# A change to a kernel

A Trainium2 kernel in raw Bass. Each change is traced through the code before it is run; then its result is given, and at the end why.

## The inputs

From the reference program:

~~~python
kernel_name = 'mk_adj_seq_d1_adj_r2_26f61b'
~~~

The reference program's inputs, by name, type and shape:

~~~text
x: float32 [4096, 256]
adj: int32 [4096, 4096]
L0_gnn_Wq: float32 [256, 256]
L0_gnn_bq: float32 [256]
L0_gnn_Wk: float32 [256, 256]
L0_gnn_bk: float32 [256]
L0_gnn_Wv: float32 [256, 256]
L0_gnn_bv: float32 [256]
L0_gnn_Wo: float32 [256, 256]
L0_gnn_bo: float32 [256]
L0_gnn_W1: float32 [1024, 256]
L0_gnn_b1: float32 [1024]
L0_gnn_W2: float32 [256, 1024]
L0_gnn_b2: float32 [256]
L0_gnn_ln1_g: float32 [256]
L0_gnn_ln1_b: float32 [256]
L0_gnn_ln2_g: float32 [256]
L0_gnn_ln2_b: float32 [256]
~~~

## The kernel

This version passes the check below. Parts that the changes do not touch are left out, as marked.

~~~python
from contextlib import ExitStack
import concourse.bass as bass
from concourse import mybir
# ... lines 4 to 10 stand in the diff
P = 128
N = 4096
D = 256
HEADS = 8
DK = D // HEADS
FF = 1024
EPS = 1e-5
TILES = N // P
GROUP = 4
GROUPS = TILES // GROUP
KC = D // P
FC = FF // P
SCALE = 1.0 / float(DK) ** 0.5
NEG = -1.0e9
MISSING = -1.0e30
BANK = 512
BANKS = 8
FOUND = 8
EDGES = [[0, 27, 94, 203, 353, 543, 774, 1047, 1360, 1713, 2108, 2544, 3020, 3537, N],
         [0, 448, 1792, N], [0, 448, 1792, N], [0, 1024, N]] + [[0, 1024, N]] * 4 + [[0, N]] * (TILES - 8)
ROOM = [16] + [8] * (TILES - 1)
CHUNKS = [1] + [2] * 7 + [3] * 8 + [3, 2, 2, 2] * 4
NSEG = [len(e) - 1 for e in EDGES]
NCH = [NSEG[t] * CHUNKS[t] for t in range(TILES)]
# ... lines 35 to 45 stand in the diff
class At:
    def __init__(self, g, j, g0):
        self.g = g + j // GROUP if j >= GROUP else g
        self.j = j % GROUP
        self.g0 = g0 + j // GROUP
        self.rep = GROUP * self.g0 + self.j
        self.par = self.rep % 2
# ... lines 53 to 66 left out
    def next(self):
        return At(self.g, self.j + 1, self.g0)
def build(nc, x, xT, adj, wqkvT, bq, bk, bqkv, woT, bo, w1T, b1, w2T, b2, g1, be1, g2, be2, out):
    with ExitStack() as ctx:
        def sb(name, shape, dt=F32):
            return ctx.enter_context(nc.sbuf_tensor(name, shape, dt))
        def sem(name):
            return ctx.enter_context(nc.semaphore(name))
        def flat(ap):
            return ap.rearrange("p a b -> p (a b)")
        ps = ctx.enter_context(nc.psum_tensor("ps", [P, BANKS, BANK], F32))
        QE, SMALL, ELL, POST, ME, ACC = 0, 2, 3, 4, 6, 7
        wqkv = sb("wqkv", [P, KC, 3 * D])
        wo = sb("wo", [P, KC, D])
        w1 = sb("w1", [P, KC, FF])
        w2 = sb("w2", [P, FC, D])
        bias_qkv = sb("bias_qkv", [P, 3 * D])
# ... lines 84 to 86 left out
        rows = {n: sb("row_" + n, [P, D]) for n in ("bo", "b2", "g1", "be1", "g2", "be2")}
        ident = sb("ident", [P, P])
        not_ident = sb("not_ident", [P, P])
        before = sb("before", [P, P])
# ... lines 91 to 99 left out
        q_all = sb("q_all", [P, TILES, D])
        kv_dram = nc.dram_tensor("kv_table", (N, 2 * D), F32, kind="Internal").ap()
        kv_self = [sb(f"kv_self{i}", [P, 2 * D]) for i in range(2)]
# ... lines 103 to 113 left out
        MOST = [max(NCH[i::2]) for i in range(2)]
# ... lines 115 to 117 left out
        spread = sb("spread", [P, REST * FOUND * HEADS])
        slot_hot = [sb(f"slot_hot{i}", [P, MOST[i] * (16 if i == 0 else 8)]) for i in range(2)]
        slot_of = [sb(f"slot_of{i}", [P, MOST[i]]) for i in range(2)]
# ... lines 121 to 134 stand in the diff
        recip = sb("recip", [P, HEADS])
        flag = sb("flag", [P, 1], I32)
        flag_f = sb("flag_f", [P, 1])
# ... lines 138 to 145 stand in the diff
        s_kv_out = [sem("s_kv_out0"), sem("s_kv_out1")]
        adj_loaded = [sem("adj_loaded0"), sem("adj_loaded1")]
        diag_clear = sem("diag_clear")
# ... lines 149 to 166 left out
        product_ready = sem("product_ready")
# ... lines 168 to 175 left out
        top_all_ready = sem("top_all_ready")
        me_ps = sem("me_ps")
        below_ready = sem("below_ready")
        probs_ready = sem("probs_ready")
        weighted = sem("weighted")
        acc_ps = sem("acc_ps")
# ... lines 182 to 196 left out
        post = {"g": GROUP, **views, **post_signals("p_")}
        ff_flat = flat(post_buffers["ffT"][:])
        xbuf = ff_flat[:, 0:2 * KC * GROUP * P].rearrange("p (b k n) -> p b k n", b=2, k=KC)
        words = NCH[0] * ROOM[0] * HEADS
        spread_of = [ff_flat[:, 0:words], spread[:]]
        rt_of = [ff_flat[:, words:words + NCH[0] * P].rearrange("p (c n) -> p c n", n=P), rt[0][:], rt[1][:]]
        lots = words + NCH[0] * P
        picked_of = [ff_flat[:, lots:lots + NCH[0] * ROOM[0]], picked[:]]
        absent_of = [ff_flat[:, lots + NCH[0] * ROOM[0]:lots + 2 * NCH[0] * ROOM[0]], absent[:]]
# ... lines 206 to 217 stand in the diff
        gstat = sb("gstat", [P, 4])
        gpost = {"g": 1, **{n: (v[:, 0:1] if n in ("ctx", "x", "h1", "stats", "mv", "rstd") else v) for n, v in views.items()},
                 **post_signals("g_")}
        gpost["ctxT"] = post_buffers["ctxT"][:, :, 0:P]
        gpost["ffT"] = post_buffers["ffT"][:, :, 0:P]
        (s_gx, s_gkt_ps, s_gkt, s_gadj, s_gmask, s_gdiag, s_gxq, s_gqt_ps, s_gqt, s_gscores, s_gmasked, s_gmax, s_gnm,
# ... lines 224 to 230 stand in the diff
        x_rows = x.rearrange("(t p) d -> p t d", p=P)
        out_rows = out.rearrange("(t p) d -> p t d", p=P)
        xT_cols = xT.rearrange("(k p) n -> p k n", p=P)
        def wait(eng, s, value):
            if not isinstance(value, int) or value > 0:
                eng.wait_ge(s, value)
        def unit_range(q):
            return q.total(U_AT)
        def per_unit(table, q, u):
            at = unit_range(q) + u
            return table[:, bass.ds(at, 1)] if not isinstance(at, int) else table[:, at:at + 1]
        def lists(q, u):
            if q.rep == 0:
# ... lines 244 to 249 stand in the diff
            a = adj_buf[q.par]
            cols = EDGES[q.rep]
            dve.wait_ge(adj_loaded[q.par], (q.g * 2 + q.j // 2 + 1) * 16)
            diag = a[:, bass.ds(q.t * P, P)] if not isinstance(q.t, int) else a[:, q.t * P:(q.t + 1) * P]
            wait(dve, extracted, q.t)
            nc.vector.tensor_tensor(diag, diag, not_ident[:], ALU.mult).then_inc(diag_clear, 1)
# ... lines 256 to 284 left out
        def count_act(act, q):
            act.wait_ge(diag_clear, q.t + 1)
            wait(act, counted, q.t)
            for u in range(q.nseg):
                lo, hi = EDGES[q.rep][u], EDGES[q.rep][u + 1]
                last = nc.scalar.activation(counted_out[:, lo:hi], adj_buf[q.par][:, lo:hi], ACT.Copy,
                                            accum_out=per_unit(counts, q, u))
            last.then_inc(counted, 1)
# ... lines 293 to 337 left out
        def distance_act(act, q):
            wait(act, me_ps, q.t - 1)
            if q.rep == 0:
                act.wait_ge(s_qkv_ps, TILES)
            act.wait_ge(starts_ready, q.g + 1)
            for u in range(q.nseg):
                w = q.per * P
                last = nc.scalar.activation(flat(rt_of[buf(q)])[:, u * w:(u + 1) * w], edge_no[:, 0:w], ACT.Abs,
                                            bias=per_unit(neg_mid, q, u))
            last.then_inc(distance, 1)
        def rt_dve(dve, q):
            dve.wait_ge(distance, q.t + 1)
            for u in range(q.nseg):
                w = q.per * P
                part = flat(rt_of[buf(q)])[:, u * w:(u + 1) * w]
                last = nc.vector.tensor_scalar(part, part, per_unit(half, q, u), None, ALU.is_le)
            last.then_inc(rt_ready, 1)
        def lists_pe(pe, q, prefixes):
            pe.wait_ge(rt_ready, q.t + 1)
            pe.wait_ge(starts_ready, prefixes)
            wait(pe, onehot_ready, q.t)
            w = q.room + 2
            for c in range(q.nch):
                last = nc.tensor.matmul(ps[:, SMALL, c * w:(c + 1) * w], rt_of[buf(q)][:, c, :], lists(q, c // q.per),
                                        start=True, stop=True)
            last.then_inc(lists_ps, 1)
        def hot(q):
            return slot_hot[q.par][:, 0:q.nch * q.room].rearrange("p (c k) -> p c k", k=q.room)
        def cols_dve(dve, q):
# ... lines 367 to 370 left out
            nc.vector.tensor_tensor(slots.rearrange("p (u c) -> p u c", c=q.per),
                                    edge_col[:, 0:q.per].unsqueeze(1).to_broadcast([P, q.nseg, q.per]),
                                    at[:, :, q.room].rearrange("p (u c) -> p u c", c=q.per), ALU.subtract).then_inc(slots_ready, 1)
            nc.vector.tensor_copy(row_of[q.par][:, 0:q.nch], at[:, :, q.room + 1])
            dve.wait_ge(slots_ready, q.t + 1)
            nc.vector.tensor_tensor(hot(q), slot_no[:, 0:q.room].unsqueeze(1).to_broadcast([P, q.nch, q.room]),
                                    slots.unsqueeze(2).to_broadcast([P, q.nch, q.room]), ALU.is_equal).then_inc(hot_ready, 1)
            dve.wait_ge(hot_ready, q.t + 1)
            wait(dve, cols_ready, q.t)
# ... lines 380 to 398 stand in the diff
            wait(act, acc_ps, q.t - 1)
            rows_at = bass.ds(q.t * P, P) if not isinstance(q.t, int) else slice(q.t * P, (q.t + 1) * P)
            act.dma_start(kv_self[q.par][:], kv_dram[rows_at, :]).then_inc(self_loaded[q.par], 16)
        def q_tile(q):
            return q_all[:, bass.ds(q.t, 1), :] if not isinstance(q.t, int) else q_all[:, q.t:q.t + 1, :]
        def fills(q):
# ... lines 405 to 411 stand in the diff
                    last = nc.tensor.matmul(ps[:, bank, c * D:(c + 1) * D], rt_of[buf(q)][:, c0 + c, :], flat(q_tile(q)),
                                            start=True, stop=True)
                last.then_inc(qe_ps, 1)
        def scores_dve(dve, q):
            dve.wait_ge(gathered[q.par], (q.total(G_AT) + q.nch) * 16)
            for bank, c0, n, place, number in fills(q):
# ... lines 418 to 442 stand in the diff
            pe.wait_ge(onehot_ready, q.t + 1)
            w = q.room * HEADS
            for u in range(q.nseg):
                for c in range(q.per):
                    k = u * q.per + c
                    bank, off = ELL + u * w // BANK, u * w % BANK
                    last = nc.tensor.matmul(ps[:, bank, off:off + w], onehot_of[buf(q)][:, k, :],
                                            spread_of[1 if q.rep else 0][:, k * w:(k + 1) * w], start=(c == 0), stop=(c == q.per - 1))
            last.then_inc(ell_ps, 1)
        def top_dve(dve, q):
            wait(dve, ell_masked, q.t)
            for u in range(q.nseg):
                last = nc.vector.tensor_scalar(absent_of[1 if q.rep else 0][:, u * q.room:(u + 1) * q.room], slot_no[:, 0:q.room], per_unit(counts, q, u), MISSING,
                                               ALU.is_ge, ALU.mult)
            last.then_inc(absent_ready, 1)
            dve.wait_ge(absent_ready, q.t + 1)
            dve.wait_ge(ell_ps, q.t + 1)
            k = q.nseg * q.room
            masked = spread_of[1 if q.rep else 0][:, 0:k * HEADS]
            src = flat(ps[:, ELL:ELL + (k * HEADS + BANK - 1) // BANK, :])[:, 0:k * HEADS]
            nc.vector.tensor_tensor(masked.rearrange("p (k h) -> p k h", h=HEADS), src.rearrange("p (k h) -> p k h", h=HEADS),
                                    absent_of[1 if q.rep else 0][:, 0:k].unsqueeze(2).to_broadcast([P, k, HEADS]), ALU.add).then_inc(ell_masked, 1)
# ... lines 465 to 488 stand in the diff
            last.then_inc(weighted, 1)
        def sum_pe(pe, q):
            pe.wait_ge(weighted, q.t + 1)
# ... lines 492 to 498 stand in the diff
            wait(dve, ctx_ready, q.t)
            nc.vector.reciprocal(recip[:], ps[:, ACC, 0:HEADS]).then_inc(recip_ready, 1)
            dve.wait_ge(recip_ready, q.t + 1)
            if q.j == 0:
                wait(dve, post["ctxT_ps"], q.g)
            nc.vector.tensor_tensor(post["ctx"][:, q.j, :].rearrange("p (h d) -> p h d", d=DK),
                                    ps[:, ACC, HEADS:HEADS + D].rearrange("p (h d) -> p h d", d=DK),
                                    recip[:].unsqueeze(2).to_broadcast([P, HEADS, DK]), ALU.mult).then_inc(ctx_ready, 1)
# ... lines 507 to 509 left out
        def post_store(sp, q, n, t):
            sp.wait_ge(q["final"], n + 1)
# ... lines 512 to 519 left out
        def post_pe_ctx(pe, q, n, bank, ctx_sem, ctx_value):
            pe.wait_ge(ctx_sem, ctx_value)
            wait(pe, q["res2"], n)
            transposed(pe, q["ctx"], q["g"], bank, q["ctxT_ps"])
        def post_pe_attn(pe, q, n, bank):
            pe.wait_ge(q["ctxT_done"], n + 1)
# ... lines 526 to 530 left out
        def post_pe_h1(pe, q, n, bank):
            pe.wait_ge(q["h1_done"], n + 1)
            transposed(pe, q["h1"], q["g"], bank, q["h1T_ps"])
        def post_pe_ff(pe, q, n, bank, fs):
            for f in fs:
                if f == 0:
                    pe.wait_ge(q["h1T"], n + 1)
                if f >= 2:
                    pe.wait_ge(q["ff"], n * FC + f - 1)
                for k in range(KC):
                    last = nc.tensor.matmul(ps[:, bank + f % 2, 0:q["g"] * P], w1[:, k, f * P:(f + 1) * P], q["ctxT"][:, k, :],
                                            start=(k == 0), stop=(k == KC - 1))
                last.then_inc(q["ff_ps"], 1)
        def post_pe_out(pe, q, n, bank, js):
            for j in js:
                if j == 0:
                    pe.wait_ge(q["ff"], (n + 1) * FC)
                for f in range(FC):
                    last = nc.tensor.matmul(ps[:, bank + j * D // BANK, j * D % BANK:j * D % BANK + D],
                                            q["ffT"][:, f, j * P:(j + 1) * P], w2[:, f, :], start=(f == 0), stop=(f == FC - 1))
                if j == q["g"] - 1:
                    last.then_inc(q["out_ps"], 1)
        def post_act_copy(act, q, n, bank, ready, done):
            w = KC * q["g"] * P
            act.wait_ge(q[ready], n + 1)
            src = flat(ps[:, bank:bank + (w + BANK - 1) // BANK, :])[:, 0:w]
            nc.scalar.copy(q["ctxT"], src.rearrange("p (k n) -> p k n", k=KC)).then_inc(q[done], 1)
        def post_act_ff(act, q, n, bank, fs):
            for f in fs:
                act.wait_ge(q["ff_ps"], n * FC + f + 1)
                nc.scalar.activation(q["ffT"][:, f, :], ps[:, bank + f % 2, 0:q["g"] * P], ACT.Relu,
                                     bias=bias_1T[:, f:f + 1]).then_inc(q["ff"], 1)
        def post_dve_sum(dve, q, n, bank, k):
            g = q["g"]
            w = g * D
            src = flat(ps[:, bank:bank + (w + BANK - 1) // BANK, :])[:, 0:w]
            ps_ready, other, add, res, mv_done = ((q["attn_ps"], q["x_biased"], q["x"], q["res1"], q["mv1"]) if k == 0 else
# ... lines 568 to 700 left out
        def general_dve(dve):
            with dve.Fori(0, TILES) as t:
                dve.wait_ge(s_gadj, (t + 1) * 16)
                nc.vector.tensor_tensor(gadj[:, bass.ds(t * P, P)], gadj[:, bass.ds(t * P, P)], ident[:], ALU.add).then_inc(s_gdiag, 1)
                dve.wait_ge(s_gdiag, t + 1)
                nc.vector.tensor_scalar(gmask, gadj, 0.0, NEG, ALU.is_equal, ALU.mult).then_inc(s_gmask, 1)
                dve.wait_ge(s_gmask, t + 1)
                for h in range(HEADS):
                    n = t * HEADS + h
                    dve.wait_ge(s_gscores, n + 1)
                    nc.vector.tensor_tensor(gS, flat(ps[:]), gmask, ALU.add).then_inc(s_gmasked, 1)
                    dve.wait_ge(s_gmasked, n + 1)
                    nc.vector.tensor_reduce(gstat[:, 0:1], gS, AX_X, ALU.max).then_inc(s_gmax, 1)
                    dve.wait_ge(s_gmax, n + 1)
                    nc.vector.tensor_scalar(gstat[:, 1:2], gstat[:, 0:1], -SCALE, None, ALU.mult).then_inc(s_gnm, 1)
# ... lines 716 to 719 left out
                    nc.vector.tensor_scalar(gpost["ctx"][:, 0, h * DK:(h + 1) * DK], ps[:, BANKS - 1, 0:DK], gstat[:, 3:4], None,
                                            ALU.mult).then_inc(s_gctx, 1)
# ... lines 722 to 725 left out
        def general(eng, path):
            eng.wait_ge(flag_ready, 1)
            eng.wait_ge(post["stored"], GROUPS * 16)
            raised = eng.value_load(flag[0:1, 0:1], min_val=0, max_val=1)
            with eng.If(raised > 0):
                path(eng)
            eng.wait_ge(flag_ready, 1)
        def loops(eng, group):
            group(0, 0)
            group(1, 1)
            with eng.Fori(2, 4) as g:
                group(g, 2)
            with eng.Fori(4, GROUPS - 1) as g:
                group(g, 4)
            group(GROUPS - 1, GROUPS - 1)
        block = ctx.enter_context(nc.Block())
        @block.sync
        def _(sp):
            def load_adj(q):
                wait(sp, extracted, q.t - 1)
# ... lines 746 to 763 stand in the diff
            general(sp, general_sync)
        @block.gpsimd
        def _(pool):
            for t, v in ((ident, 0.0), (neg_half, -0.5), (eps_col, EPS), (not_ident, 1.0), (before, 1.0), (all_ones, 1.0),
                         (ones8, 1)):
                nc.gpsimd.memset(t[:], v).then_inc(s_const, 1)
            for b in adj_buf:
                nc.gpsimd.memset(b[:, N:N + FOUND], 1).then_inc(s_const, 1)
            pool.wait_ge(s_const, 9)
            diagonal = [[-1, P]]
            nc.gpsimd.affine_select(out=ident[:], in_=ident[:], compare_op=ALU.not_equal, fill=1.0, base=0,
                                    pattern=diagonal, channel_multiplier=1).then_inc(s_const, 1)
            nc.gpsimd.affine_select(out=not_ident[:], in_=not_ident[:], compare_op=ALU.not_equal, fill=0.0, base=0,
                                    pattern=diagonal, channel_multiplier=1).then_inc(s_const, 1)
            nc.gpsimd.affine_select(out=before[:], in_=before[:], compare_op=ALU.is_gt, fill=0.0, base=0,
                                    pattern=[[1, P]], channel_multiplier=-1).then_inc(s_const, 1)
            exact = {"allow_small_or_imprecise_dtypes": True}
            nc.gpsimd.iota(row_1[:], [[1, P]], base=1, channel_multiplier=0, **exact).then_inc(s_const, 1)
            nc.gpsimd.iota(edge_no[:], [[1, 3 * P]], base=0, channel_multiplier=0, **exact).then_inc(s_const, 1)
            nc.gpsimd.iota(edge_col[:], [[P, 3]], base=0, channel_multiplier=1, **exact).then_inc(s_const, 1)
            nc.gpsimd.iota(slot_no[:], [[1, max(ROOM)]], base=0, channel_multiplier=0, **exact).then_inc(s_const, 1)
            nc.gpsimd.iota(first_idx[:, :, ROOM[0] + 1], [[0, NSEG[0]]], base=1, channel_multiplier=1, **exact).then_inc(s_const, 1)
            nc.gpsimd.iota(idx_all[:, :, FOUND + 1], [[0, UNITS - NSEG[0]]], base=1, channel_multiplier=1, **exact).then_inc(s_const, 1)
            u = 0
            while u < UNITS:
                t = [i for i in range(TILES) if U_AT[i] <= u < U_AT[i + 1]][0]
                end = t
                while end < TILES and CHUNKS[end] == CHUNKS[t]:
# ... lines 792 to 820 stand in the diff
                    if j == 0 and g0 > 0:
                        post_pool_bias(pool, post, n)
                    if j == 1 and g0 > 0:
                        post_pool_affine(pool, post, n, 0)
                    if j == 2 and g0 > 0:
                        post_pool_b2(pool, post, n)
# ... lines 827 to 834 left out
                post_pool_affine(pool, post, n, 1)
                post_store(pool, post, n, n * GROUP)
# ... lines 837 to 844 stand in the diff
            for name, src in (("bo", bo), ("b2", b2), ("g1", g1), ("be1", be1), ("g2", g2), ("be2", be2)):
                act.dma_start(rows[name][:], src.to_broadcast([P, D])).then_inc(s_weights, 16)
            def take(t, par, i):
                act.wait_ge(s_qkv_ps, t + 1)
                wait(act, s_kv_out[par], i * 16)
# ... lines 850 to 864 stand in the diff
            distance_act(act, At(0, 0, 0))
            distance_act(act, At(0, 1, 0))
            def group(g, g0):
                n = g - 1
                for j in range(GROUP):
                    q = At(g, j, g0)
# ... lines 871 to 888 stand in the diff
                        wait(act, post["res1"], g)
                        act.wait_ge(acc_ps, 1)
                        post_load(act, post, g, g * GROUP)
            loops(act, group)
            n = GROUPS - 1
            post_act_copy(act, post, n, POST, "ctxT_ps", "ctxT_done")
            post_act_copy(act, post, n, POST, "h1T_ps", "h1T")
            post_act_ff(act, post, n, POST, range(FC))
# ... lines 897 to 907 stand in the diff
                        for at, cols in ((bank, slice(D, 3 * D)), (bank + 1, slice(0, D))):
                            for k in range(KC):
                                last = nc.tensor.matmul(ps[:, at, 0:cols.stop - cols.start], xbuf[:, half_no, k, r * P:(r + 1) * P],
                                                        wqkv[:, k, cols], start=(k == 0), stop=(k == KC - 1))
                        last.then_inc(s_qkv_ps, 1)
            project(0)
# ... lines 914 to 957 stand in the diff
            n = GROUPS - 1
            post_pe_ctx(pe, post, n, POST, ctx_ready, TILES)
            post_pe_attn(pe, post, n, POST)
# ... lines 961 to 965 left out
        def _(dve):
            dve.wait_ge(s_const, CONSTS)
            dve.wait_ge(s_holds, HOLDS)
            def extract(g, j, g0):
                q = At(g, j, g0)
                extract_dve(dve, q, q.total(HUNT_AT))
# ... lines 972 to 975 left out
            with dve.Fori(2, 4) as g:
                for j in range(GROUP):
                    extract(g, j, 2)
# ... lines 979 to 1012 stand in the diff
            loops(dve, group)
            for n in (GROUPS - 2, GROUPS - 1):
                for k in ((1,) if n == GROUPS - 2 else (0, 1)):
                    post_dve_sum(dve, post, n, POST, k)
                    post_dve_norm(dve, post, n, k)
            nc.vector.tensor_reduce(flag_f[:], flat(bad[:]), AX_X, ALU.max).then_inc(flag_link, 1)
# ... lines 1019 to 1052 left out
~~~

## The check

Each version is built for the chip and then run in the instruction-level simulator with its race detector on. The run must end, and the outputs must be finite and agree with the reference within bounds. A version can fail by a data race, a semaphore race, a deadlock, NaN or inf, wrong values, a read of memory that it has not written, or a refusal by the build. The simulator fills memory that was never written with NaN and refuses most reads of bytes that still belong to an earlier tile.

## Change 1, to the kernel above

~~~diff
--- before.py
+++ after.py
@@ -4,7 +4,6 @@
 ALU = mybir.AluOpType
 ACT = mybir.ActivationFunctionType
 F32 = mybir.dt.float32
-BF16 = mybir.dt.bfloat16
 I32 = mybir.dt.int32
 U32 = mybir.dt.uint32
 AX_X = mybir.AxisListType.X
@@ -35,11 +34,13 @@
 FILLS = [(c + 1) // 2 for c in NCH]
 UNITS = sum(NSEG)
 AHEAD = 16
+LAG = 2
 def running(values):
     out = [0]
     for v in values:
         out.append(out[-1] + v)
     return out
+KV_AT = [0, NCH[0], 0, NCH[2]] + [NCH[2] + NCH[3], NCH[0], 0, NCH[2]] * (TILES // GROUP - 1)
 U_AT = running(NSEG)
 F_AT = running(FILLS)
 G_AT = [sum(NCH[i] for i in range(t % 2, t, 2)) for t in range(TILES + 2)]
@@ -121,14 +122,13 @@
         row_of = [sb(f"row_of{i}", [P, MOST[i]]) for i in range(2)]
         col_of = [sb(f"col_of{i}", [P, MOST[i]], U32) for i in range(2)]
         picked = sb("picked", [P, REST * FOUND])
-        kv = [sb(f"kv{i}", [P, MOST[i], 2 * D]) for i in range(2)]
+        kv_slots = sb("kv_slots", [P, NCH[0] + NCH[1], 2 * D])
         product = [sb(f"product{i}", [P, 2, D]) for i in range(2)]
-        product_self = sb("product_self", [P, D])
-        s_e = sb("s_e", [P, MOST[0], HEADS])
-        s_self = sb("s_self", [P, HEADS])
+        s_e = [sb(f"s_e{i}", [P, MOST[i], HEADS]) for i in range(2)]
+        s_self = [sb(f"s_self{i}", [P, HEADS]) for i in range(2)]
         absent = sb("absent", [P, max(NSEG[1:]) * FOUND])
         top = sb("top", [P, HEADS])
-        top_all = sb("top_all", [P, HEADS])
+        top_all = [sb(f"top_all{i}", [P, HEADS]) for i in range(2)]
         below = sb("below", [P, MOST[0] + 1, HEADS])
         spare_dve = sb("spare_dve", [P, GROUP])
         spare_pool = sb("spare_pool", [P, GROUP])
@@ -138,8 +138,10 @@
         s_const = sem("s_const")
         s_holds = sem("s_holds")
         HOLDS = len([t for t in range(TILES) if t == 0 or CHUNKS[t] != CHUNKS[t - 1]])
+        s_first_weights = sem("s_first_weights")
         s_weights = sem("s_weights")
         s_x = [sem("s_x0"), sem("s_x1")]
+        s_x_later = [sem("s_x_later0"), sem("s_x_later1")]
         s_qkv_ps = sem("s_qkv_ps")
         s_qkv_raw = sem("s_qkv_raw")
         s_qkv = sem("s_qkv")
@@ -206,12 +208,12 @@
         onehot_of = [x_h1[:].rearrange("p a b c -> p (a b c)")[:, 0:NCH[0] * P].rearrange("p (c n) -> p c n", n=P),
                      onehot[0][:], onehot[1][:]]
         gKT = q_all[:].rearrange("p t d -> p (t d)").rearrange("p (k n) -> p k n", k=KC)
-        gmask = flat(kv[0][:])[:, 0:N]
+        gmask = flat(kv_slots[:])[:, 0:N]
         gS = adj_buf[1][:, 0:N].bitcast(F32)
         gadj = adj_buf[0][:, 0:N]
         gXT = xbuf[:, 0]
         gx = xbuf[:, 1, :, 0:P]
-        g_small = flat(kv[1][:])
+        g_small = flat(kv_slots[:])[:, N:]
         gQT = g_small[:, 0:KC * P].rearrange("p (k n) -> p k n", k=KC)
         gPT = g_small[:, KC * P:KC * P + 8 * P]
         gV = g_small[:, KC * P + 8 * P:KC * P + 8 * P + TILES * DK].rearrange("p (t d) -> p t d", d=DK)
@@ -224,7 +226,7 @@
          s_gprobs, s_gpt_ps, s_gpt, s_gpv, s_grl, s_gctx, s_gv) = [sem(n) for n in (
             "s_gx s_gkt_ps s_gkt s_gadj s_gmask s_gdiag s_gxq s_gqt_ps s_gqt s_gscores s_gmasked s_gmax s_gnm "
             "s_gprobs s_gpt_ps s_gpt s_gpv s_grl s_gctx s_gv").split()]
-        WEIGHT_DMAS = 8 + len(rows)
+        WEIGHT_DMAS = 6 + len(rows)
         CONSTS = 18
         PT_TILES = 8
         PT_PARTS = TILES // PT_TILES
@@ -244,6 +246,8 @@
                 return first_idx[:, u, :]
             at = unit_range(q) + u - NSEG[0]
             return flat(idx_all[:, bass.ds(at, 1), :]) if not isinstance(at, int) else idx_all[:, at, :]
+        def kv(q):
+            return kv_slots[:, KV_AT[q.rep]:KV_AT[q.rep] + q.nch, :]
         def buf(q):
             return 0 if q.rep == 0 else 1 + q.par
         def extract_dve(dve, q, n):
@@ -380,19 +384,23 @@
             pick = picked_of[1 if q.rep else 0][:, 0:q.nch * q.room].rearrange("p (c k) -> p c k", k=q.room)
             nc.vector.tensor_tensor(pick, hot(q), at[:, :, 0:q.room], ALU.mult).then_inc(picked_ready, 1)
             dve.wait_ge(picked_ready, q.t + 1)
-            wait(dve, acc_ps, q.t - 1)
             with nc.allow_low_precision(reason="one whole number below 4096 and zeros"):
                 nc.vector.tensor_reduce(col_of[q.par][:, 0:q.nch], pick, AX_X, ALU.add).then_inc(cols_ready, 1)
+        def onehot_dve(dve, q):
+            wait(dve, acc_ps, q.t - 1)
             for c in range(q.nch):
                 last = nc.vector.tensor_scalar(onehot_of[buf(q)][:, c, :], row_1[:], row_of[q.par][:, c:c + 1], None, ALU.is_equal)
             last.then_inc(onehot_ready, 1)
         def gather_pool(pool, q):
             pool.wait_ge(cols_ready, q.t + 1)
-            wait(pool, acc_ps, q.t - 1)
+            if q.rep in (2, 3):
+                pool.wait_ge(acc_ps, 1)
+            else:
+                wait(pool, acc_ps, q.t - 3)
             if not isinstance(q.t, int):
                 nc.gpsimd.tensor_tensor(spare_pool[:, q.j:q.j + 1], eps_col[:, 0:1], eps_col[:, 0:1], ALU.add)
             for c in range(q.nch):
-                nc.gpsimd.indirect_dma_start(kv[q.par][:, c, :], None, kv_dram,
+                nc.gpsimd.indirect_dma_start(kv(q)[:, c, :], None, kv_dram,
                                              bass.IndirectOffsetOnAxis(ap=col_of[q.par][:, c:c + 1], axis=0)
                                              ).then_inc(gathered[q.par], 16)
         def self_load(act, q):
@@ -405,7 +413,7 @@
             for f in range(q.fills):
                 place = q.first_fill + f
                 yield QE + place % 2, 2 * f, min(2, q.nch - 2 * f), place, q.total(F_AT) + f
-        def spread_queries_pe(pe, q, only=None):
+        def spread_queries_pe(pe, q):
             for i, (bank, c0, n, place, number) in enumerate(fills(q)):
                 wait(pe, product_ready, number if place == 0 else number - 1)
                 for c in range(n):
@@ -418,25 +426,25 @@
                 dve.wait_ge(qe_ps, number + 1)
                 wait(dve, scores_ready, number if place == 0 else number - 1)
                 nc.vector.tensor_tensor(product[place % 2][:, 0:n, :], ps[:, bank, 0:n * D].rearrange("p (c d) -> p c d", d=D),
-                                        kv[q.par][:, c0:c0 + n, 0:D], ALU.mult).then_inc(product_ready, 1)
+                                        kv(q)[:, c0:c0 + n, 0:D], ALU.mult).then_inc(product_ready, 1)
                 dve.wait_ge(product_ready, number + 1)
                 if c0 == 0:
-                    wait(dve, below_ready, q.t)
-                nc.vector.tensor_reduce(s_e[:, c0:c0 + n, :].rearrange("p c h -> p (c h)"),
+                    wait(dve, below_ready, q.t - 1)
+                nc.vector.tensor_reduce(s_e[q.par][:, c0:c0 + n, :].rearrange("p c h -> p (c h)"),
                                         product[place % 2][:, 0:n, :].rearrange("p c (h d) -> p (c h) d", d=DK), AX_X, ALU.add
                                         ).then_inc(scores_ready, 1)
         def self_dve(dve, q):
             dve.wait_ge(self_loaded[q.par], (q.g * 2 + q.j // 2 + 1) * 16)
-            wait(dve, self_score, q.t)
-            nc.vector.tensor_tensor(product_self[:].unsqueeze(1), q_tile(q), kv_self[q.par][:, 0:D].unsqueeze(1), ALU.mult).then_inc(self_product, 1)
+            keys = kv_self[q.par][:, 0:D]
+            nc.vector.tensor_tensor(keys.unsqueeze(1), q_tile(q), keys.unsqueeze(1), ALU.mult).then_inc(self_product, 1)
             dve.wait_ge(self_product, q.t + 1)
-            nc.vector.tensor_reduce(s_self[:], product_self[:].rearrange("p (h d) -> p h d", d=DK), AX_X, ALU.add).then_inc(self_score, 1)
+            nc.vector.tensor_reduce(s_self[q.par][:], keys.rearrange("p (h d) -> p h d", d=DK), AX_X, ALU.add).then_inc(self_score, 1)
         def spread_dve(dve, q):
             dve.wait_ge(scores_ready, q.total(F_AT) + q.fills)
             w = q.room * HEADS
             dst = spread_of[1 if q.rep else 0][:, 0:q.nch * w].rearrange("p (c k h) -> p c k h", k=q.room, h=HEADS)
             nc.vector.tensor_tensor(dst, hot(q).unsqueeze(3).to_broadcast([P, q.nch, q.room, HEADS]),
-                                    s_e[:, 0:q.nch, :].unsqueeze(2).to_broadcast([P, q.nch, q.room, HEADS]), ALU.mult
+                                    s_e[q.par][:, 0:q.nch, :].unsqueeze(2).to_broadcast([P, q.nch, q.room, HEADS]), ALU.mult
                                     ).then_inc(spread_ready, 1)
         def ell_pe(pe, q):
             pe.wait_ge(spread_ready, q.t + 1)
@@ -465,24 +473,24 @@
             dve.wait_ge(ell_masked, q.t + 1)
             nc.vector.tensor_reduce(top[:], masked.rearrange("p (k h) -> p h k", h=HEADS), AX_X, ALU.max).then_inc(top_ready, 1)
             dve.wait_ge(top_ready, q.t + 1)
-            nc.vector.tensor_tensor(top_all[:], top[:], s_self[:], ALU.max).then_inc(top_all_ready, 1)
+            nc.vector.tensor_tensor(top_all[q.par][:], top[:], s_self[q.par][:], ALU.max).then_inc(top_all_ready, 1)
         def me_pe(pe, q):
             pe.wait_ge(top_all_ready, q.t + 1)
             for c in range(q.nch):
-                last = nc.tensor.matmul(ps[:, ME, c * HEADS:(c + 1) * HEADS], rt_of[buf(q)][:, c, :], top_all[:], start=True, stop=True)
+                last = nc.tensor.matmul(ps[:, ME, c * HEADS:(c + 1) * HEADS], rt_of[buf(q)][:, c, :], top_all[q.par][:], start=True, stop=True)
             last.then_inc(me_ps, 1)
         def below_dve(dve, q):
             dve.wait_ge(me_ps, q.t + 1)
-            nc.vector.tensor_tensor(below[:, q.nch, :], s_self[:], top_all[:], ALU.subtract)
-            nc.vector.tensor_tensor(flat(below[:, 0:q.nch, :]), flat(s_e[:, 0:q.nch, :]), ps[:, ME, 0:q.nch * HEADS], ALU.subtract
+            nc.vector.tensor_tensor(below[:, q.nch, :], s_self[q.par][:], top_all[q.par][:], ALU.subtract)
+            nc.vector.tensor_tensor(flat(below[:, 0:q.nch, :]), flat(s_e[q.par][:, 0:q.nch, :]), ps[:, ME, 0:q.nch * HEADS], ALU.subtract
                                     ).then_inc(below_ready, 1)
         def probs_act(act, q):
             act.wait_ge(below_ready, q.t + 1)
-            nc.scalar.activation(kv[q.par][:, 0:q.nch, D - HEADS:D], below[:, 0:q.nch, :], ACT.Exp, scale=SCALE)
+            nc.scalar.activation(kv(q)[:, :, D - HEADS:D], below[:, 0:q.nch, :], ACT.Exp, scale=SCALE)
             nc.scalar.activation(kv_self[q.par][:, D - HEADS:D], below[:, q.nch, :], ACT.Exp, scale=SCALE).then_inc(probs_ready, 1)
         def weight_dve(dve, q):
             dve.wait_ge(probs_ready, q.t + 1)
-            for v, p, n in ((kv[q.par][:, 0:q.nch, D:2 * D], kv[q.par][:, 0:q.nch, D - HEADS:D], q.nch),
+            for v, p, n in ((kv(q)[:, :, D:2 * D], kv(q)[:, :, D - HEADS:D], q.nch),
                             (kv_self[q.par][:, D:2 * D].unsqueeze(1), kv_self[q.par][:, D - HEADS:D].unsqueeze(1), 1)):
                 v = v.rearrange("p c (h d) -> p c h d", d=DK)
                 last = nc.vector.tensor_tensor(v, v, p.unsqueeze(3).to_broadcast([P, n, HEADS, DK]), ALU.mult)
@@ -492,7 +500,7 @@
             wait(pe, ctx_ready, q.t)
             w = slice(D - HEADS, 2 * D)
             for c in range(q.nch):
-                nc.tensor.matmul(ps[:, ACC, 0:D + HEADS], onehot_of[buf(q)][:, c, :], kv[q.par][:, c, w], start=(c == 0), stop=False)
+                nc.tensor.matmul(ps[:, ACC, 0:D + HEADS], onehot_of[buf(q)][:, c, :], kv(q)[:, c, w], start=(c == 0), stop=False)
             nc.tensor.matmul(ps[:, ACC, 0:D + HEADS], ident[:], kv_self[q.par][:, w], start=False, stop=True).then_inc(acc_ps, 1)
         def ctx_dve(dve, q):
             dve.wait_ge(acc_ps, q.t + 1)
@@ -746,18 +754,11 @@
                 wait(sp, counted, q.t - 1)
                 rows_at = bass.ds(q.t * P, P) if not isinstance(q.t, int) else slice(q.t * P, (q.t + 1) * P)
                 sp.dma_start(adj_buf[q.par][:, 0:N], adj[rows_at, :]).then_inc(adj_loaded[q.par], 16)
-            def load_x(c):
-                wait(sp, s_qkv_ps, (c - 1) * GROUP)
-                sp.dma_start(xbuf[:, c % 2], xT_cols[:, :, c * GROUP * P:(c + 1) * GROUP * P]).then_inc(s_x[c % 2], 16)
-            load_x(0)
-            load_x(1)
             load_adj(At(0, 0, 0))
-            load_adj(At(0, 1, 0))
-            for k in range(1, AHEAD // 2):
-                for t in (2 * k, 2 * k + 1):
-                    load_adj(At(t // GROUP, t % GROUP, t // GROUP))
-                if k + 1 < GROUPS:
-                    load_x(k + 1)
+            for c in range(2):
+                sp.dma_start(xbuf[:, c], xT_cols[:, :, c * GROUP * P:(c + 1) * GROUP * P]).then_inc(s_x[c], 16)
+            for t in range(1, AHEAD):
+                load_adj(At(t // GROUP, t % GROUP, t // GROUP))
             with sp.Fori(AHEAD // GROUP, GROUPS) as g:
                 for j in range(GROUP):
                     load_adj(At(g, j, AHEAD // GROUP))
@@ -792,29 +793,39 @@
                     end += 1
                 nc.gpsimd.memset(holds[:, u:U_AT[end]], float(CHUNKS[t] * P)).then_inc(s_holds, 1)
                 u = U_AT[end]
-            pool.wait_ge(s_weights, 16 * WEIGHT_DMAS)
-            with pool.Fori(0, TILES // 2) as i:
-                for par in range(2):
-                    t = i * 2 + par
-                    pool.wait_ge(s_qkv_raw, t + 1)
-                    nc.gpsimd.tensor_tensor(q_all[:, bass.ds(t, 1), :], q_all[:, bass.ds(t, 1), :],
-                                            bias_qkv[:, 0:D].unsqueeze(1), ALU.add)
-                    nc.gpsimd.tensor_tensor(kv_self[par][:], kv_self[par][:], bias_qkv[:, D:3 * D], ALU.add).then_inc(s_qkv, 1)
-                    pool.wait_ge(s_qkv, t + 1)
-                    pool.dma_start(kv_dram[bass.ds(t * P, P), :], kv_self[par][:]).then_inc(s_kv_out[par], 16)
+            pool.wait_ge(s_first_weights, 2 * 16)
+            def add_biases(t, par):
+                pool.wait_ge(s_qkv_raw, t + 1)
+                q_at = q_all[:, bass.ds(t, 1), :] if not isinstance(t, int) else q_all[:, t:t + 1, :]
+                nc.gpsimd.tensor_tensor(q_at, q_at, bias_qkv[:, 0:D].unsqueeze(1), ALU.add)
+                nc.gpsimd.tensor_tensor(kv_self[par][:], kv_self[par][:], bias_qkv[:, D:3 * D], ALU.add).then_inc(s_qkv, 1)
+                pool.wait_ge(s_qkv, t + 1)
+                rows_at = bass.ds(t * P, P) if not isinstance(t, int) else slice(t * P, (t + 1) * P)
+                pool.dma_start(kv_dram[rows_at, :], kv_self[par][:]).then_inc(s_kv_out[par], 16)
+            def project_pair(i, last):
+                for half_no in range(2):
+                    for r in range(GROUP):
+                        add_biases((i * 2 + half_no) * GROUP + r, r % 2)
+                    if not last:
+                        cols = ((i + 1) * 2 + half_no) * GROUP * P
+                        pool.dma_start(xbuf[:, half_no], xT_cols[:, :, bass.ds(cols, GROUP * P)]).then_inc(s_x_later[half_no], 16)
+            with pool.Fori(0, GROUPS // 2 - 1) as i:
+                project_pair(i, False)
+            project_pair(GROUPS // 2 - 1, True)
             for par in range(2):
                 pool.wait_ge(s_kv_out[par], TILES // 2 * 16)
             gather_pool(pool, At(0, 0, 0))
+            gather_pool(pool, At(0, 1, 0))
             def group(g, g0):
                 n = g - 1
                 for j in range(GROUP):
                     q = At(g, j, g0)
+                    if q.rep + 2 < TILES:
+                        gather_pool(pool, q.next().next())
                     if j == 0 and g0 > 1:
                         post_pool_rstd(pool, post, n - 1, 1)
                     if j == 1 and g0 > 0:
                         post_pool_rstd(pool, post, n, 0)
-                    if q.rep + 1 < TILES:
-                        gather_pool(pool, q.next())
                     if j == 0 and g0 > 1:
                         post_pool_affine(pool, post, n - 1, 1)
                         post_store(pool, post, n - 1, (n - 1) * GROUP)
@@ -837,8 +848,10 @@
             general(pool, general_pool)
         @block.scalar
         def _(act):
-            for dst, src in ((wqkv, wqkvT.rearrange("(k p) n -> p k n", p=P)), (bias_qkv, bqkv.to_broadcast([P, 3 * D])),
-                             (wo, woT.rearrange("(k p) n -> p k n", p=P)),
+            for dst, src in ((wqkv, wqkvT.rearrange("(k p) n -> p k n", p=P)), (bias_qkv, bqkv.to_broadcast([P, 3 * D]))):
+                act.dma_start(dst[:], src).then_inc(s_first_weights, 16)
+            count_act(act, At(0, 0, 0))
+            for dst, src in ((wo, woT.rearrange("(k p) n -> p k n", p=P)),
                              (w1, w1T.rearrange("(k p) n -> p k n", p=P)), (w2, w2T.rearrange("(k p) n -> p k n", p=P)),
                              (bias_qT, bq), (bias_kT, bk), (bias_1T, b1)):
                 act.dma_start(dst[:], src).then_inc(s_weights, 16)
@@ -850,15 +863,21 @@
                 nc.scalar.copy(kv_self[par][:], ps[:, 6 * par, :])
                 q_at = q_all[:, bass.ds(t, 1), :] if not isinstance(t, int) else q_all[:, t:t + 1, :]
                 nc.scalar.copy(q_at, ps[:, 6 * par + 1:6 * par + 2, 0:D]).then_inc(s_qkv_raw, 1)
-            for i in range(8):
+            for i in range(LAG):
                 take(2 * i, 0, i)
                 take(2 * i + 1, 1, i)
-                count_act(act, At(i // GROUP, i % GROUP, i // GROUP))
-            with act.Fori(2, 4) as g:
+            def take_and_count(g, g0):
                 for j in range(GROUP):
-                    for par in range(2):
-                        take(g * 8 + 2 * j + par, par, g * GROUP + j)
-                    count_act(act, At(g, j, 2))
+                    i = g * GROUP + j + LAG
+                    if GROUP * g0 + j + LAG < TILES // 2:
+                        take(i * 2, 0, i)
+                        take(i * 2 + 1, 1, i)
+                    if GROUP * g0 + j > 0:
+                        count_act(act, At(g, j, g0))
+            take_and_count(0, 0)
+            take_and_count(1, 1)
+            take_and_count(2, 2)
+            take_and_count(3, 3)
             for par in range(2):
                 act.wait_ge(s_kv_out[par], TILES // 2 * 16)
             self_load(act, At(0, 0, 0))
@@ -871,18 +890,17 @@
                     later = g0 > 0
                     if q.rep + 1 < TILES:
                         self_load(act, q.next())
-                    if j == 0 and later:
-                        post_act_copy(act, post, n, POST, "ctxT_ps", "ctxT_done")
-                    if j == 2 and later:
+                    if q.rep + 2 < TILES:
+                        distance_act(act, q.next().next())
+                    if later and j == 2:
                         post_act_copy(act, post, n, POST, "h1T_ps", "h1T")
-                        post_act_ff(act, post, n, POST, range(0, 4))
-                    if j == 3 and later:
+                    if later and j == 3:
                         post_act_ff(act, post, n, POST, range(6, 8))
                     probs_act(act, q)
-                    if j == 2 and later:
-                        post_act_ff(act, post, n, POST, range(4, 6))
-                    if q.rep + 2 < TILES:
-                        distance_act(act, q.next().next())
+                    if later and j == 0:
+                        post_act_copy(act, post, n, POST, "ctxT_ps", "ctxT_done")
+                    if later and j == 2:
+                        post_act_ff(act, post, n, POST, range(0, 6))
                     if g0 < 4:
                         count_act(act, At(g, j + AHEAD, g0))
                     if j == 3:
@@ -897,11 +915,13 @@
             general(act, general_act)
         @block.tensor
         def _(pe):
-            pe.wait_ge(s_weights, 16 * WEIGHT_DMAS)
-            pe.wait_ge(s_const, CONSTS)
+            pe.wait_ge(s_first_weights, 2 * 16)
             def project(i):
                 for half_no in range(2):
-                    pe.wait_ge(s_x[half_no], (i + 1) * 16)
+                    if isinstance(i, int):
+                        pe.wait_ge(s_x[half_no], 16)
+                    else:
+                        pe.wait_ge(s_x_later[half_no], i * 16)
                     for r in range(GROUP):
                         bank = 6 * (r % 2)
                         wait(pe, s_qkv_raw, (i * 2 + half_no) * GROUP + r - 1)
@@ -914,44 +934,53 @@
             with pe.Fori(1, GROUPS // 2) as i:
                 project(i)
             pe.wait_ge(s_qkv, TILES)
+            pe.wait_ge(s_weights, 16 * WEIGHT_DMAS)
+            pe.wait_ge(s_const, CONSTS)
             for g in range(4):
                 starts_pe(pe, g, g)
-            lists_pe(pe, At(0, 0, 0), 4)
-            spread_queries_pe(pe, At(0, 0, 0))
+            t0, t1 = At(0, 0, 0), At(0, 1, 0)
+            lists_pe(pe, t0, 4)
+            spread_queries_pe(pe, t0)
+            lists_pe(pe, t1, 4)
+            ell_pe(pe, t0)
+            me_pe(pe, t0)
+            spread_queries_pe(pe, t1)
             def group(g, g0):
                 n = g - 1
                 for j in range(GROUP):
                     q = At(g, j, g0)
                     later = g0 > 0
+                    if q.rep + 2 < TILES:
+                        lists_pe(pe, q.next().next(), g + 4 if g0 < 4 else GROUPS)
+                    if later and j == 2:
+                        post_pe_h1(pe, post, n, POST)
+                    if later and j == 3:
+                        post_pe_ff(pe, post, n, POST, range(6, 8))
                     if q.rep + 1 < TILES:
-                        lists_pe(pe, q.next(), g + 4 if g0 < 4 else GROUPS)
+                        ell_pe(pe, q.next())
                     if later and j == 0:
                         post_pe_ctx(pe, post, n, POST, ctx_ready, g * GROUP)
+                    if q.rep + 2 < TILES and FILLS[q.rep + 2] <= 2:
+                        spread_queries_pe(pe, q.next().next())
                     if later and j == 2:
-                        post_pe_ff(pe, post, n, POST, range(0, 2))
-                    if later and j == 3:
-                        post_pe_ff(pe, post, n, POST, range(6, 8))
-                    ell_pe(pe, q)
-                    if later and j == 2:
-                        post_pe_ff(pe, post, n, POST, range(2, 4))
+                        post_pe_ff(pe, post, n, POST, range(0, 3))
                     if later and j == 3:
                         post_pe_out(pe, post, n, POST, range(0, 1))
-                    me_pe(pe, q)
+                    sum_pe(pe, q)
+                    if later and j == 2:
+                        post_pe_ff(pe, post, n, POST, range(3, 4))
+                    if later and j == 3:
+                        post_pe_out(pe, post, n, POST, range(1, 2))
+                    if q.rep + 1 < TILES:
+                        me_pe(pe, q.next())
+                    if q.rep + 2 < TILES and FILLS[q.rep + 2] > 2:
+                        spread_queries_pe(pe, q.next().next())
                     if later and j == 0:
                         post_pe_attn(pe, post, n, POST)
                     if later and j == 2:
-                        post_pe_ff(pe, post, n, POST, range(4, 5))
-                    if later and j == 3:
-                        post_pe_out(pe, post, n, POST, range(1, 2))
-                    sum_pe(pe, q)
-                    if later and j == 1:
-                        post_pe_h1(pe, post, n, POST)
-                    if later and j == 2:
-                        post_pe_ff(pe, post, n, POST, range(5, 6))
+                        post_pe_ff(pe, post, n, POST, range(4, 6))
                     if later and j == 3:
                         post_pe_out(pe, post, n, POST, range(2, 4))
-                    if q.rep + 1 < TILES:
-                        spread_queries_pe(pe, q.next())
                 if g0 < 4:
                     starts_pe(pe, g + 4, g0 + 4)
             loops(pe, group)
@@ -979,34 +1008,49 @@
                 starts_over(dve, g, 2)
             for g in range(4):
                 starts_dve(dve, g, g)
-            rt_dve(dve, At(0, 0, 0))
-            cols_dve(dve, At(0, 0, 0))
+            t0, t1 = At(0, 0, 0), At(0, 1, 0)
+            rt_dve(dve, t0)
+            cols_dve(dve, t0)
+            onehot_dve(dve, t0)
+            rt_dve(dve, t1)
+            scores_dve(dve, t0)
+            self_dve(dve, t0)
+            spread_dve(dve, t0)
+            cols_dve(dve, t1)
+            top_dve(dve, t0)
+            onehot_dve(dve, t1)
             def group(g, g0):
                 n = g - 1
                 for j in range(GROUP):
                     q = At(g, j, g0)
                     later = g0 > 0
+                    q1, q2 = q.next(), q.next().next()
+                    if q2.rep < TILES:
+                        rt_dve(dve, q2)
+                    if q1.rep < TILES:
+                        scores_dve(dve, q1)
+                    below_dve(dve, q)
+                    if q1.rep < TILES:
+                        self_dve(dve, q1)
+                        spread_dve(dve, q1)
+                    if q2.rep < TILES:
+                        cols_dve(dve, q2)
+                    weight_dve(dve, q)
                     if g0 > 1 and j == 0:
                         post_dve_sum(dve, post, n - 1, POST, 1)
                     if later and j == 1:
                         post_dve_sum(dve, post, n, POST, 0)
-                    if q.rep + 1 < TILES:
-                        rt_dve(dve, q.next())
-                    scores_dve(dve, q)
-                    self_dve(dve, q)
-                    spread_dve(dve, q)
+                    if q1.rep < TILES:
+                        top_dve(dve, q1)
+                    if g0 < 4:
+                        extract(g, j + AHEAD, g0)
                     if g0 > 1 and j == 0:
                         post_dve_norm(dve, post, n - 1, 1)
                     if later and j == 1:
                         post_dve_norm(dve, post, n, 0)
-                    if q.rep + 1 < TILES:
-                        cols_dve(dve, q.next())
-                    top_dve(dve, q)
-                    if g0 < 4:
-                        extract(g, j + AHEAD, g0)
-                    below_dve(dve, q)
-                    weight_dve(dve, q)
                     ctx_dve(dve, q)
+                    if q2.rep < TILES:
+                        onehot_dve(dve, q2)
                 if g0 < 4:
                     starts_over(dve, g + 4, g0 + 4)
                     starts_dve(dve, g + 4, g0 + 4)
~~~

### Trace

**Step 1. Hunks in order.**
- BF16 is dropped. LAG = 2 and KV_AT (kv slot offsets by rep) are added.
- kv[0], kv[1] become one kv_slots. product_self goes. s_e, s_self and top_all get parity copies.
- s_first_weights and s_x_later are added. WEIGHT_DMAS becomes 6 + 6.
- gmask and g_small are views of kv_slots.
- onehot_dve is split from cols_dve. gather_pool waits on `acc_ps` for t-3.
- scores, self, top, me, below, probs, weight and sum use the new buffers.
- SP: adjacency 0 goes first, and only x chunks 0 and 1 are loaded there.
- Pool: add_biases, project_pair with the later x loads, gathers two tiles ahead.
- ACT: early count, takes with LAG, reordered group.
- PE and DVE: a prologue for tiles 0 and 1. Lists, queries, cols, onehot and rt now run for `q.next().next()`.

**Step 2. Shapes and KV_AT.** EDGES[0] has 15 entries, so NCH[0] = 14. NCH[1] = NCH[2] = 6, NCH[3..7] = 4, NCH[8..15] = 3. CHUNKS from 16 on is [3,2,2,2] repeated, so NCH[16] = 3 and NCH[17..19] = 2. kv_slots has 20 chunks: rep 0 at 0..13, rep 1 at 14..19, rep 2 at 0..5, rep 3 at 6..9, rep 4 at 10..13, rep 5 at 14..17. Live neighbours do not overlap. The old total was also 14 + 6. gmask takes 4096 of 10240 elements and leaves 6144 for g_small, where kv[1] gave 3072.

**Step 3. Slot reuse.** Tiles 2 and 3 overwrite tile 0's slots after `pool.wait_ge(acc_ps, 1)`. Tile 4 waits 1 (slots of tile 0), tile 5 waits 2 (slots of tile 1), tile 6 waits 3 (tile 2). This is ordered by `wait(pool, acc_ps, q.t - 3)`. col_of[par] for t+2 is rewritten after scores of t waited on gathered[par], so the index reads are over.

**Step 4. Weights.** Pool no longer waits on s_weights. Are rows read too early? Pool reaches group 1 only after waits on acc_ps, and PE raises acc_ps only after `pe.wait_ge(s_weights, 16 * WEIGHT_DMAS)`. The DMAs are wo, w1, w2, three biases and six rows, 12 in all. bias_qkv and wqkv are covered by s_first_weights at 32.

**Step 5. x chunks and takes.** Pool issues chunk 2(i+1)+half after s_qkv_raw of that half's last tile, which follows PE's reads. i runs 0..2, giving chunks 2..7. PE at i = 1..3 waits s_x_later at 16, 32, 48. ACT takes i = 0, 1, then 2..15; it counts tile 0 early and 1..15 later. The early count needs diag_clear 1, and Pool supplies the constants before waiting on weights. No cycle.

**Step 6. Prologue and first group.** PE lists(1) waits onehot_ready 1, which DVE gives before scores(0). ell(0) needs spread(0), then top(0), me(0). In group 0, distance(2) waits me_ps 1, already coming. Tile 2 has 3 fills and its queries stand last; fill three needs product_ready from scores(2), which DVE reaches after onehot(2) on acc_ps 1. That moves forward. Tiles with at most 2 fills need only tile t+1's products.

**Step 7. Single buffers.** below is rewritten after weight of the previous tile waited on probs_ready. The one spread buffer is rewritten after top waited on ell_ps. me(1) overwrites bank 6 only after top_all_ready 2, behind below(0) on DVE. At j == 2, PE feed-forward pieces 0..5 match ACT's range(0, 6), and nothing PE does between them needs ACT past that point.

**Step 8. Loop boundaries: does the body for rep fit the real tile two ahead?** At gives rep = GROUP * g0 + j with g0 raised once per wrap. In `Fori(2, 4)`, g0 = 2.
- j = 2: next().next() is rep 12, real tile 12 at g = 2 and 16 at g = 3. NCH is 3 for both.
- j = 3: next() is rep 12, again 3. next().next() is rep 13, real tile 13 at g = 2 and **17** at g = 3. NCH[13] = 3, NCH[17] = 2.

The old code made only distance_act run two ahead, where a third chunk of rt is surplus and no count depends on it. Other stages ran one ahead, where [3,2,2,2] agrees at 12/16. Now rt, lists, cols, onehot, gather and queries cross this boundary with rep 13. CHUNKS is unchanged. In `Fori(4, GROUPS - 1)`, rep 21 stands for 21, 25, 29, all 2, so only tile 17 is hit. The lines of At that set nch are left out; NCH[rep] is the reading that every use supports.

**Step 9. Effect on gathered[1].** At g = 3, j = 3, `for c in range(q.nch)` issues three gathers for tile 17, adding 48. At g = 4, j = 0, scores uses rep 17: `dve.wait_ge(gathered[q.par], (q.total(G_AT) + q.nch) * 16)` asks for 32 above the old total. Three DMAs are in flight on one semaphore and the wait asks for two. The Trainium skill's DMA page ("Why a DMA increments its semaphore by 16") says a count below the full sum does not tell which transfers landed, since engines finish independently. Different increments can meet this wait. Nothing earlier orders the three gathers: cols_ready starts them all together, and gathers of tile 19 come only after cols(19).

**Step 10. Effect on qe_ps.** Queries for tile 17 run FILLS[13] = 2 fills, while scores with rep 17 consumes FILLS[17] = 1. From scores(18) on, `dve.wait_ge(qe_ps, number + 1)` is met one fill early. Likewise tile 19's wait on gathered[1] is one DMA short. product_ready stays consistent and surplus increments block nobody, so no deadlock follows.

**Step 11. Forecast.** Everything before group 4 closes. The fault is certain on every schedule: tile 17 is prepared with three chunks and consumed with two. The first wait it spoils is scores(17) on gathered[1], which a mix of three unordered DMA completions can satisfy; wrong numbers would be last. A semaphore race is the likeliest first report, with a data race as the close alternative.

Verdict before the run: it fails with a semaphore race (chance of passing: 8 in 100).

### Result

The version failed with a semaphore race.

~~~text
SemaphoreRace: DVE (I-7070) waits for semaphore $132 gathered1 >= 512, which can be met by Pool (I-804) (incremented it to 496), Pool (I-807) (incremented it to 512) and also by Pool (I-807) (incremented it to 512), Pool (I-810) (incremented it to 528): on hardware the wait may pass after either.
~~~

## Trying a fix

Step 9 found this: tiles 1 to 15 bring gathered1 to 480, tile 17's three gathers (I-804, I-807, I-810) reach 528, and DVE asks for 512. Tile 17 needs rep 13's chunk count, and tiles 21, 25 and 29 must match; `CHUNKS` sets every count, step 10's fills included.

~~~diff
--- before.py
+++ after.py
@@ -29,5 +29,5 @@
          [0, 448, 1792, N], [0, 448, 1792, N], [0, 1024, N]] + [[0, 1024, N]] * 4 + [[0, N]] * (TILES - 8)
 ROOM = [16] + [8] * (TILES - 1)
-CHUNKS = [1] + [2] * 7 + [3] * 8 + [3, 2, 2, 2] * 4
+CHUNKS = [1] + [2] * 7 + [3] * 8 + [3, 3, 2, 2] * 4
 NSEG = [len(e) - 1 for e in EDGES]
 NCH = [NSEG[t] * CHUNKS[t] for t in range(TILES)]
~~~

Rep 13 and tile 17 now both have three chunks and two fills, so the wait becomes 528, the sum of all gathers, and the qe_ps counts agree again. Reps 17 and 21 also stand for equal tiles. Buffers already hold three chunks and KV_AT leaves six at that slot. The risks are a left-out line that assumes the old pattern and a later fault that the stop hid; both seem smaller than the evidence for the repair. Chance of passing: 84 in 100.

The patched version passed the check.

The check passes, so the stop on gathered1 is gone and no later fault showed; the patched version was not run on a chip. The patch cures the fault: producer and consumer counts agree, and the two-tile lookahead stays. It gives up the smaller count of tiles 17, 21, 25 and 29, which now gather three chunks each. "`CHUNKS` sets every count" is too wide: `NCH` also multiplies by `NSEG`, 1 for these tiles.

## Why change 1 failed

Tile 17 is gathered with rep 13's three chunks, but `scores_dve` waits with rep 17's two. The message shows the result: two different pairs of increments can meet the wait for 512. The increment that the wait does not count is a race here because it is ordered neither after the wait nor after the increments that the wait counts. The Trainium skill's DMA page adds that only the full count shows that all data has landed, so on a chip DVE may read kv rows before they arrive. Before the change the same loop and table were safe because the gather ran one tile ahead, and reps 12 and 16 both have 3 chunks.

The trace in hindsight. The forecast was right. Step 8 decided it, by setting rep 13 against real tile 17, and step 9 reached the very wait. Step 8 has one false phrase, "Other stages ran one ahead": before the change `scores_dve(dve, q)` and `ell_pe(pe, q)` ran on the current tile; lists, rt, cols, gather and queries ran one ahead. The conclusion is unaffected. Step 8 also rested on left-out lines of At for nch, which the message's numbers bear out. Step 10's surplus qe_ps increment and tile 19's short wait follow from the printed counts, but the run stopped before reporting either; the patched version has neither, since its counts agree.

To carry over. When a change lengthens the lookahead across a runtime loop whose body is traced with representative tile numbers, compare each count that a wait depends on, as the producer uses it, with the consumer's for each real tile on every trip, at the new distance. The trip that hands over to the next loop is the one that failed here.
